# A change to a kernel

A Trainium2 kernel in raw Bass. Each change is traced through the code before it is run; then its result is given, and at the end why.

## The inputs

From the reference program:

~~~python
kernel_name = 'mk_adj_preln_d4_adj_r2_fb45a6'
~~~

The reference program's inputs, by name, type and shape:

~~~text
x: float32 [8, 1024, 128]
adj: int32 [8, 1024, 1024]
L0_gnn_W: float32 [256, 128]
L0_gnn_b: float32 [128]
L1_gnn_W_msg: float32 [128, 128]
L1_gnn_W_upd: float32 [128, 128]
L1_gnn_bias: float32 [128]
L2_gnn_W: float32 [128, 128]
L2_gnn_a: float32 [1, 256]
L3_gnn_W: float32 [128, 128]
L3_gnn_a: float32 [1, 256]
~~~

## The kernel

This version passes the check below. Parts that the changes do not touch are left out, as marked.

~~~python
from contextlib import ExitStack
import numpy as np
import concourse.bass as bass
from concourse import mybir
DT = mybir.dt
ALU = mybir.AluOpType
ACT = mybir.ActivationFunctionType
AX = mybir.AxisListType
B, N, C = 8, 1024, 128
# ... lines 10 to 21 stand in the diff
CODE = 128
HALF = N // 2
SLOPE = 0.2
EPS = 1e-5
# ... lines 26 to 32 stand in the diff
    x_v = x.rearrange("b (t p) c -> b p t c", p=P)
    out_v = out.rearrange("b (t p) c -> b p t c", p=P)
    adj_v = adj.rearrange("b (t p) m -> b p t m", p=P)
    table = [nc.dram_tensor(f"h0_table{i}", [ROWS, C], f32, kind="Internal").ap() for i in range(2)]
    ctx = ExitStack()
    with ctx:
        def sb(name, shape, dt=f32):
            return ctx.enter_context(nc.sbuf_tensor(name, shape, dt))
# ... lines 41 to 44 left out
        ident = sb("ident", [P, P])
        ident16 = sb("ident16", [P, P], f16)
        mask_pos = sb("mask_pos", [P, P], bf16)
        mask_neg = sb("mask_neg", [P, P], bf16)
# ... lines 49 to 64 stand in the diff
        adj_s = sb("adj_s", [P, T, N], f16)
        adj_l = sb("adj_l", [P, 4, N], f16)
        adj_t = [sb(f"adj_t{i}", [P, T, N], f16) for i in range(2)]
# ... lines 68 to 79 stand in the diff
        one_hot = [sb(f"one_hot{i}", [P, T, HALF], f16) for i in range(2)]
        h0_hi, h0_lo = sb("h0_hi", [P, T, C], f16), sb("h0_lo", [P, T, C], f16)
        picked = sb("picked", [P, N])
        ones16 = sb("ones16", [P, P], f16)
        upper = sb("upper", [P, P], f16)
# ... lines 85 to 88 left out
        e_s = [sb(f"e_s{i}", [P, T, HALF]) for i in range(2)]
        e_two = sb("e_two", [P, 2, HALF])
        rel = e_two[:, :, :].rearrange("p a n -> p (a n)")
# ... lines 92 to 114 stand in the diff
        t0 = sb("t0", [P, T])
        var = sb("var", [P, T])
        degsum = [sb(f"degsum{i}", [P, T]) for i in range(2)]
# ... lines 118 to 124 left out
        row = sb("row", [P, N], bf16)
        least = sb("least", [P, 1])
# ... lines 127 to 133 stand in the diff
        ps_t = [ps(f"ps_t{i}", [P, N], f16) for i in range(2)]
        ps_zb = ps_z[0:6, 1, :].bitcast(bf16)
# ... lines 136 to 138 left out
        s_wt = sem("s_wt")
        s_wc = sem("s_wc")
        s_wsd = sem("s_wsd")
        s_wsc = sem("s_wsc")
        s_zero = sem("s_zero")
        s_xl = sem("s_xl")
        s_xs = sem("s_xs")
        s_adj = sem("s_adj")
        s_lead = [sem(f"s_lead{i}") for i in range(2)]
        s_lt = sem("s_lt")
        s_at = sem("s_at")
        s_code = sem("s_code")
        s_codes = sem("s_codes")
        s_coded = sem("s_coded")
        s_h0d = sem("s_h0d")
# ... lines 154 to 156 left out
        s_upto = sem("s_upto")
        s_cnt = sem("s_cnt")
        s_rank = sem("s_rank")
        s_hot = sem("s_hot")
        s_pick = sem("s_pick")
        s_picked = sem("s_picked")
        s_gate = sem("s_gate")
        s_h0 = sem("s_h0")
        s_tab = sem("s_tab")
# ... lines 166 to 171 left out
        s_p0 = sem("s_p0")
# ... lines 173 to 182 left out
        s_mask = sem("s_mask")
# ... lines 184 to 190 left out
        s_peak = sem("s_peak")
# ... lines 192 to 194 left out
        s_o = sem("s_o")
# ... lines 196 to 198 left out
        s_mean, s_meanc = sem("s_mean"), sem("s_meanc")
        s_y = sem("s_y")
        s_out = sem("s_out")
        s_chain = sem("s_chain")
        block = ctx.enter_context(nc.Block())
        units = iter(range(2 * RANKS))
        UNITS_AT = {}
        for place, n in PLACES.items():
            UNITS_AT[place] = [u for _, u in zip(range(n), units)]
        def over_graphs(eng, lead0, body, last):
            lead0()
            body(0, 0, None)
            with eng.Fori(0, (B - 2) // 2) as k:
                body(2 * k + 1, 1, 2 * k)
                body(2 * k + 2, 0, 2 * k + 1)
            body(B - 1, 1, B - 2)
            last()
# ... lines 216 to 222 stand in the diff
            for dst, src in ((b0_s, b0), (b1_s, b1)):
                sp.dma_start(dst[:, :], src.rearrange("(a c) -> a c", a=1).broadcast_to([P, C])).then_inc(s_w, 16)
# ... lines 225 to 244 stand in the diff
            def lead0():
# ... lines 246 to 266 stand in the diff
        @block.gpsimd
        def _(gp):
            G.iota(part_i[:, :], [[0, P]], base=0, channel_multiplier=1).then_inc(s_iota, 1)
            G.iota(group_i[:, :], [[-CODE, Q]], base=CODE * Q, channel_multiplier=0).then_inc(s_iota, 1)
            G.iota(member_i[:, :], [[-MEM, 32]], base=0, channel_multiplier=1).then_inc(s_iota, 1)
# ... lines 272 to 282 left out
            def gate():
                gp.sem_inc(s_gate, 1)
# ... lines 285 to 296 left out
            def pairs(b, i):
                if not (isinstance(b, int) and b == 0 and i < 2):
                    gp.wait_ge(s_lt, T * b + 2 * i - 2)
                    gate()
# ... lines 301 to 310 stand in the diff
                gp.wait_ge(s_tab, 32 * b + 32)
                gate()
                gp.wait_ge(s_idx, b + 1)
# ... lines 314 to 333 stand in the diff
            A_.activation(w3sd[:, :], ps_d[:, 2:4], ACT.Copy).then_inc(s_wsc, 1)
            def lead_tile(b, par, k):
                if k < T:
                    act.wait_ge(s_lt, T * b + k + 1)
                    A_.activation(adj_t[par][:, :, k * P:(k + 1) * P],
                                  ps_t[k % 2][:, :].rearrange("p (j n) -> p j n", j=T), ACT.Copy).then_inc(s_at, 1)
                if k > 0:
                    act.wait_ge(s_code, T * b + k)
                    if k > 2:
                        act.sem_inc(s_gate, 1)
                        act.wait_ge(s_coded, T * b + k - 2)
                    A_.activation(code_s[(k - 1) % 2][:, :], ps_t[(k - 1) % 2][:, :].bitcast(f32)[:, Q:2 * Q],
                                  ACT.Copy).then_inc(s_codes, 1)
# ... lines 347 to 365 stand in the diff
                A_.activation(h_t[:, :], ps_d[:, :], ACT.Relu).then_inc(s_htc, 1)
            def rows_of(n, value):
                act.wait_ge(s_spt, value)
                A_.activation(row[0:n, :], ps_zb[0:n, :], ACT.Copy).then_inc(s_row, 1)
# ... lines 370 to 373 left out
            def exps(d, layer, half, m):
# ... lines 375 to 382 left out
                A_.activation(e_s[half][:, m, :], ps_z[:, slot if one else 0, :], ACT.Exp, scale=k1,
                              bias=bias1[:, m:m + 1]).then_inc(s_e, 1)
# ... lines 385 to 388 left out
                A_.activation(e_two[:, slot, :], ps_z[:, slot if one else 1, :], ACT.Exp, scale=k2,
                              bias=bias2[:, m:m + 1]).then_inc(s_e, 1)
            def sums(d, layer, half):
                for n in range(T // 2):
                    q = half * (T // 2) + n
                    act.wait_ge(s_o, 16 * d + (layer - 2) * 8 + q + 1)
                    A_.activation(att[:, q, :], ps_d[:, (q % 2) * HALF:(q % 2) * HALF + C + 1], ACT.Copy)\
                      .then_inc(s_oc, 1)
# ... lines 397 to 456 stand in the diff
            def mark(ins):
                ins.then_inc(s_chain, 1)
                done[0] += 1
            def step(ins):
                mark(ins)
                dve.wait_ge(s_chain, done[0])
            def clear():
                dve.wait_ge(s_chain, done[0])
# ... lines 465 to 476 stand in the diff
            mark(V.memset(keep[:, :, 0:1], 0.0))
            mark(V.memset(keep[:, :, 1:K8], 1.0))
            mark(V.tensor_copy(ident16[:, :], ident[:, :]))
            mark(V.tensor_copy(identb[:, :], ident[:, :]))
            mark(V.tensor_scalar(mask_pos[:, :], ident[:, :], MASK_GAIN, None, ALU.mult))
# ... lines 482 to 494 stand in the diff
            def norm(src, dst):
                for t in range(T):
                    mark(V.bn_stats(st[:, t, :], src[:, t, :]))
                dve.wait_ge(s_chain, done[0])
# ... lines 499 to 507 left out
                for t in range(T - 1):
                    mark(V.tensor_scalar(dst[:, t, :], src[:, t, :], mv[:, t, 0:1], y0[:, t:t + 1],
                                         ALU.subtract, ALU.mult))
# ... lines 511 to 531 stand in the diff
                                       ALU.is_gt, ALU.mult).then_inc(s_coded, 1)
                dve.wait_ge(s_coded, T * b + t + 1)
                dve.sem_inc(s_gate, 1)
                for r in range(ROUNDS):
                    step(V.max(top[:, t, 8 * r:8 * r + 8], code[:, :]))
                    if r < ROUNDS - 1:
                        step(V.match_replace(code[:, :], top[:, t, 8 * r:8 * r + 8], code[:, :], 0.0))
            def indices(b, par):
# ... lines 540 to 553 left out
            def pooled(b, t):
                dve.wait_ge(s_rows[t % 2], 16 * SLOTS * (T // 2 * b + t // 2 + 1))
                V.tensor_reduce(pool[:, t, :], rows[t % 2][:, :, :].rearrange("p r c -> p c r"), AX.X, ALU.max)\
                 .then_inc(s_pool, 1)
            def rest_of_h0(b):
# ... lines 559 to 575 stand in the diff
                                None, ALU.is_equal).then_inc(s_hot, 1)
            def first_hot(b, par):
                dve.wait_ge(s_rank, 2 * T * (b + 1))
                hot(b, par, 0)
                hot(b, par, 1)
            def take(b, par, u):
                half = slice(u % 2 * HALF, (u % 2 + 1) * HALF)
                dve.wait_ge(s_pick, 2 * RANKS * b + u + 1)
                if u < 2:
                    V.tensor_copy(picked[:, half], ps_a[:, u % 2, :]).then_inc(s_picked, 1)
                else:
                    V.tensor_tensor(picked[:, half], picked[:, half], ps_a[:, u % 2, :], ALU.max).then_inc(s_picked, 1)
                if u + 2 < 2 * RANKS:
                    hot(b, par, u + 2)
# ... lines 590 to 601 stand in the diff
                dve.wait_ge(s_xs, 16 * d + 16)
                mark(V.scalar_tensor_tensor(x_s[:, :, :], upd[:, :, :], 0.0, x_s[:, :, :], ALU.max, ALU.add))
                dve.wait_ge(s_chain, done[0])
            def normed(d, layer):
                norm(x_s, h).then_inc(s_h, 1)
                dve.wait_ge(s_chain, done[0])
            def message_parts(d):
                dve.wait_ge(s_hi, d + 1)
                V.tensor_tensor(rest[:, :, :], ps_z[:, :, :].rearrange("p a (t c) -> p (a t) c", t=T // 2), hi[:, :, :],
                                ALU.subtract).then_inc(s_rest, 1)
                dve.wait_ge(s_mid, d + 1)
                V.tensor_tensor(lo[:, :, :], rest[:, :, :], mid[:, :, :], ALU.subtract).then_inc(s_lo, 1)
# ... lines 614 to 627 left out
            def parts(col, dst, at):
                step(V.tensor_copy(dst[:, :, at], col))
                step(V.tensor_tensor(left[:, :], col, dst[:, :, at], ALU.subtract))
                step(V.tensor_copy(dst[:, :, at + 1], left[:, :]))
                return V.tensor_tensor(dst[:, :, at + 2], left[:, :], dst[:, :, at + 1], ALU.subtract)
# ... lines 633 to 651 stand in the diff
                    step(V.tensor_scalar(left[:, :], att[:, :, C], 0.0, None, ALU.is_equal))
                    step(V.tensor_tensor(rsum[:, :], att[:, :, C], left[:, :], ALU.add))
# ... lines 654 to 669 left out
            def layer3_peaks(d):
# ... lines 671 to 690 left out
                dve.wait_ge(s_chain, done[0])
                step(parts(ucol[:, :], split6, 0))
                parts(vcol[:, :], split6, 3).then_inc(s_sp, 1)
            def layer3_end(d):
                attended(d, 3)
# ... lines 696 to 702 stand in the diff
                    else:
                        i.then_inc(s_y, 1)
                dve.wait_ge(s_chain, done[0])
# ... lines 706 to 774 stand in the diff
        def _(pe):
            mm = nc.tensor.matmul
# ... lines 777 to 786 stand in the diff
                    last = nc.tensor.transpose(dst(t), src[:, t, :], ident[:, :])
# ... lines 788 to 790 left out
            def to_z(t):
# ... lines 792 to 799 stand in the diff
                    if not (isinstance(b, int) and T * b + k < 2):
                        pe.wait_ge(s_coded, T * b + k - 1)
                    for j in range(T):
                        last = nc.tensor.transpose(ps_t[k % 2][:, j * P:(j + 1) * P],
                                                   adj_l[:, k % 4, j * P:(j + 1) * P], ident16[:, :])
                    last.then_inc(s_lt, 1)
                if k > 0:
                    n = k - 1
                    codes = ps_t[n % 2][:, :].bitcast(f32)
                    pe.wait_ge(s_at, T * b + n + 1)
                    for j in range(T):
                        at = adj_t[par][:, j, n * P:(n + 1) * P]
                        mm(codes[:, 32 * j:32 * j + 32], at, weigh[:, :], start=True, stop=True)
# ... lines 813 to 835 stand in the diff
                    if q == 0:
                        pe.wait_ge(s_hot, 2 * RANKS * b + u + 1)
                        if not (isinstance(b, int) and b == 0 and u < 2):
                            pe.wait_ge(s_picked, 2 * RANKS * b + u - 1)
                    for j in (2 * q, 2 * q + 1):
                        for k, part_k in enumerate((h0_hi, h0_lo)):
                            last = mm(ps_a[:, u % 2, :], part_k[:, j, :], one_hot[u % 2][:, j, :],
# ... lines 843 to 845 left out
            def picks(b, place):
                for u in UNITS_AT[place]:
                    pick(b, u)
            def layer0(d, par):
                pe.wait_ge(s_pool, T * d + T)
                pe.wait_ge(s_h0d, 64 * d + 64)
                transposes(h0_d, to_d)
                transposes(pool, to_z).then_inc(s_pt, 1)
                pe.wait_ge(s_h0t, d + 1)
                pe.wait_ge(s_poolt, d + 1)
                for t in range(T):
                    mm(to_d(t), h_t[:, t * P:(t + 1) * P], w0_s[:, 0, :], start=True, stop=False)
                    last = mm(to_d(t), pool_t[:, t * P:(t + 1) * P], w0_s[:, 1, :], start=False, stop=True)
                last.then_inc(s_p0, 1)
# ... lines 860 to 867 left out
            def layer1_in(d):
                h_transposes(d, 1)
                project(to_z, w1m_s[:, :]).then_inc(s_hm, 1)
                project(to_d, w1u_s[:, :]).then_inc(s_up, 1)
            def layer1(d):
                pe.wait_ge(s_adj, 16 * d + 16)
                pe.wait_ge(s_lo, d + 1)
                for j in range(T):
                    for i in range(T):
                        for k, part_k in enumerate((hi, mid, lo)):
                            last = mm(to_z(j), adj_s[:, i, j * P:(j + 1) * P], part_k[:, i, :],
                                      start=(i == 0 and k == 0), stop=(i == T - 1 and k == 2))
                last.then_inc(s_msg, 1)
# ... lines 881 to 891 left out
            def unit(par, slot, gain, sel, row, half, m):
                at = slice(half * HALF, (half + 1) * HALF)
                mm(ps_z[:, slot, :], sel[:, :], row[:, at], start=True, stop=False)
                mm(ps_z[:, slot, :], gain[:, :], mask[par][:, m, at], start=False, stop=True).then_inc(s_z, 1)
            def sums(d, layer, half, n):
# ... lines 897 to 902 left out
                for m in range(T):
# ... lines 904 to 910 stand in the diff
                for u in range(2 * T):
                    if u >= 2:
# ... lines 913 to 921 stand in the diff
                    sums(d, 2, 1, n)
            def layer3(d, par, b, g):
# ... lines 924 to 926 left out
                for half in range(2):
# ... lines 928 to 933 stand in the diff
                for u in range(2 * T):
# ... lines 935 to 937 left out
                    unit(par, 0, mask_pos, sel_a, row, u // T, u % T)
# ... lines 939 to 948 stand in the diff
                    sums(d, 3, 1, n)
                pe.wait_ge(s_oc, 16 * d + 15)
                for m in range(T):
                    last = mm(ps_d[:, 0:C], inv_n[:, :], vmat[:, m, 0:C], start=(m == 0), stop=(m == T - 1))
# ... lines 953 to 970 stand in the diff
            def body(b, par, d):
                more = not (isinstance(b, int) and b == B - 1)
# ... lines 973 to 979 stand in the diff
                        lead_tile(b + 1, 1 - par, k)
            def lead0():
# ... lines 982 to 999 left out
~~~

## The check

Each version is built for the chip and then run in the instruction-level simulator with its race detector on. The run must end, and the outputs must be finite and agree with the reference within bounds. A version can fail by a data race, a semaphore race, a deadlock, NaN or inf, wrong values, a read of memory that it has not written, or a refusal by the build. The simulator fills memory that was never written with NaN and refuses most reads of bytes that still belong to an earlier tile.

## Change 1, to the kernel above

~~~diff
--- before.py
+++ after.py
@@ -10,12 +10,11 @@
 P = 128
 T = N // P
 S = 25
-SLOTS = 18
+SLOTS = 22
 RANKS = S - SLOTS
 SCALE = 4096.0
 ROUNDS = (SLOTS + 7) // 8
 K8 = 8 * ROUNDS
-SPLIT = 4
 MEM = 4
 Q = N // MEM
 PAT = 2 ** MEM
@@ -26,7 +25,7 @@
 FP8_BIG = 2.0 ** 15
 MASK_GAIN = 2.0 ** 85
 ROWS = Q * PAT + 1
-PLACES = {"norm2": 1, "layer2": 4, "norm3": 1, "peaks": 0, "layer3": 8}
+PLACES = {"norm3": 2, "peaks": 2, "layer3": 2 * RANKS - 4}
 def build(nc, x, adj, w0, b0, w1m, w1u, b1, w2, a2, w3, a3, out):
     f32, f16, bf16, i32, u32, fp8 = DT.float32, DT.float16, DT.bfloat16, DT.int32, DT.uint32, DT.float8e5
     V, A_, G = nc.vector, nc.scalar, nc.gpsimd
@@ -49,16 +48,13 @@
         identb = sb("identb", [P, P], bf16)
         group = sb("group", [P, Q], f16)
         weigh = sb("weigh", [P, 32], f16)
-        weigh_f = sb("weigh_f", [P, 32])
-        first_row = sb("first_row", [P, P], f16)
         keep = sb("keep", [P, T, K8])
         sel_a = sb("sel_a", [P, P], bf16)
         sel_b = sb("sel_b", [P, P], bf16)
         inv_n = sb("inv_n", [P, P])
-        zrow = sb("zrow", [1, C])
         w0_s = sb("w0_s", [P, 2, C])
-        w1m_s, w1u_s, w2_s, w3_s = (sb(n, [P, C]) for n in ("w1m_s", "w1u_s", "w2_s", "w3_s"))
-        w2t, w3t = sb("w2t", [P, C]), sb("w3t", [P, C])
+        w1m_s, w1u_s, w2_s = (sb(n, [P, C]) for n in ("w1m_s", "w1u_s", "w2_s"))
+        w3t = sb("w3t", [P, C])
         a2_s, a3_s = sb("a2_s", [P, 2]), sb("a3_s", [P, 2])
         w2sd, w3sd = sb("w2sd", [P, 2]), sb("w3sd", [P, 2])
         b0_s, b1_s = sb("b0_s", [P, C]), sb("b1_s", [P, C])
@@ -68,12 +64,11 @@
         mask = [sb(f"mask{i}", [P, T, N], fp8) for i in range(2)]
         x_lead = sb("x_lead", [P, T, C])
         x_s = sb("x_s", [P, T, C])
-        subsets0 = sb("subsets0", [P, PAT, C])
+        subsets = sb("subsets", [P, PAT, C])
         code_s = [sb(f"code_s{i}", [P, Q]) for i in range(2)]
         code = sb("code", [P, Q])
         top = sb("top", [P, T, K8])
         topi = sb("topi", [P, T, K8], i32)
-        cum = sb("cum", [P, T, K8])
         idx = [sb(f"idx{i}", [P, T, K8], u32) for i in range(2)]
         rows = [sb(f"rows{i}", [P, SLOTS, C]) for i in range(2)]
         pool = sb("pool", [P, T, C])
@@ -92,23 +87,28 @@
         def in_e(i, k, dt=f32):
             flat = e_s[i][:, :, :].rearrange("p t n -> p (t n)").bitcast(dt)
             return flat[:, k * N:(k + 1) * N].rearrange("p (t c) -> p t c", t=T)
-        subsets = [subsets0[:, :, :], e_s[1][:, 0:2 * N // HALF, :].rearrange("p t n -> p (t n)").rearrange("p (r c) -> p r c", r=PAT)]
         setup = in_e(1, 3).rearrange("p t c -> p (t c)")
+        w3_s = setup[:, 7 * P:8 * P]
+        w2t = in_e(1, 2)[:, 0, :]
+        weigh_f = in_e(1, 2)[:, 1, 0:32]
+        zrow = in_e(1, 2)[0:1, 2, :]
         part, upper_f, member = (setup[:, k * P:(k + 1) * P] for k in range(3))
         part_i, member_i = (setup[:, k * P:(k + 1) * P].bitcast(i32) for k in (3, 4))
         member, member_i = member[:, 0:32], member_i[:, 0:32]
         group_i = setup[:, 5 * P:5 * P + Q].bitcast(i32)
         h0_d = in_e(0, 0)
         h0_r = in_e(0, 2)
-        upto = [in_e(0, 6 + i, f16).rearrange("p t c -> p (t c)") for i in range(2)]
+        upto = [in_e(0, j, f16).rearrange("p t c -> p (t c)") for j in range(T)]
         pool_t = in_e(0, 1).rearrange("p t c -> p (t c)")
         upd = in_e(1, 0)
         rest = in_e(1, 1)
+        mean_s = upd[:, 0, :]
         hi, mid, lo = (in_e(1, k, bf16) for k in (4, 5, 6))
         def in_h(k):
             flat = h[:, :, :].rearrange("p t c -> p (t c)").bitcast(i32)
             return flat[:, k * T * K8:(k + 1) * T * K8].rearrange("p (t k) -> p t k", t=T)
         subset, count, over, less = (in_h(k) for k in range(4))
+        cum = in_h(4).bitcast(f32)
         st = sb("st", [P, T, 6])
         mv = sb("mv", [P, T, 2])
         y0 = sb("y0", [P, T])
@@ -127,7 +127,6 @@
         wmax, zmax, peak, ucol, vcol, empty = (sb(n, [P, T]) for n in
                                                ("wmax", "zmax", "peak", "ucol", "vcol", "empty"))
         rsum = sb("rsum", [P, T])
-        mean_s = sb("mean_s", [P, C])
         ps_d = ps("ps_d", [P, N])
         ps_z = ps("ps_z", [P, 2, HALF])
         ps_a = ps("ps_a", [P, 2, HALF])
@@ -216,7 +215,7 @@
         @block.sync
         def _(sp):
             for dst, src in ((w0_s[:, :, :], w0.rearrange("(k p) c -> p k c", p=P)), (w1m_s[:, :], w1m),
-                             (w1u_s[:, :], w1u), (w2_s[:, :], w2), (w3_s[:, :], w3)):
+                             (w1u_s[:, :], w1u), (w2_s[:, :], w2), (w3_s, w3)):
                 sp.dma_start(dst, src).then_inc(s_w, 16)
             for dst, src in ((a2_s, a2), (a3_s, a3)):
                 sp.dma_start(dst[:, :], src.rearrange("a (k c) -> (a c) k", k=2), allow_slow_non_contiguous=True).then_inc(s_w, 16)
@@ -225,20 +224,17 @@
             def lead(b):
                 sp.wait_ge(s_h0, 2 * b)
                 sp.dma_start(x_lead[:, :, :], x[b].rearrange("(p t) c -> p t c", t=T)).then_inc(s_xl, 16)
-            def put_table(b, par):
-                for g in range(2):
-                    sp.wait_ge(s_h0, 2 * b + g + 1)
-                    sp.dma_start(table[par][0:Q * PAT, :].rearrange("(p g r) c -> g p (r c)", g=2, r=PAT)[g],
-                                 subsets[g]).then_inc(s_tab, 16)
+            def put_table(b, par, g):
+                sp.wait_ge(s_h0, 2 * b + g + 1)
+                sp.dma_start(table[par][0:Q * PAT, :].rearrange("(p g r) c -> g p (r c)", g=2, r=PAT)[g],
+                             subsets[:, :, :]).then_inc(s_tab, 16)
             def h0_back(dst, par, done):
                 single = table[par][0:Q * PAT, :].rearrange("(t a r) c -> r a t c", a=P // MEM, r=PAT)
                 for m in range(MEM):
                     sp.dma_start(dst[m:P:MEM], single[PAT // 2 >> m]).then_inc(done, 16)
-            def dense_in(d, par):
+            def dense_in(d):
                 sp.wait_ge(s_out, 16 * d + 16)
                 sp.dma_start(x_s[:, :, :], x_v[d]).then_inc(s_xs, 16)
-                sp.wait_ge(s_tab, 32 * d + 32)
-                h0_back(h0_d, par, s_h0d)
             def dense_out(d):
                 sp.wait_ge(s_y, d + 1)
                 sp.dma_start(out_v[d], x_s[:, :, :]).then_inc(s_out, 16)
@@ -246,21 +242,33 @@
                 sp.sem_inc(s_out, 16)
                 sp.wait_ge(s_const, 1)
                 for i in range(2):
-                    sp.dma_start(table[i][Q * PAT:ROWS, :], zrow[:, :]).then_inc(s_zero, 16)
+                    sp.dma_start(table[i][Q * PAT:ROWS, :], zrow).then_inc(s_zero, 16)
                 lead(0)
-                put_table(0, 0)
+                put_table(0, 0, 0)
+                put_table(0, 0, 1)
             def body(b, par, d):
+                more = not (isinstance(b, int) and b == B - 1)
+                if more:
+                    lead(b + 1)
                 if d is not None:
-                    dense_in(d, 1 - par)
+                    dense_in(d)
                 sp.wait_ge(s_tab, 32 * b + 32)
+                if not (isinstance(b, int) and b == 0):
+                    sp.wait_ge(s_p0, b)
                 h0_back(h0_r, par, s_h0r)
-                if not (isinstance(b, int) and b == B - 1):
-                    lead(b + 1)
-                    put_table(b + 1, 1 - par)
+                if more:
+                    put_table(b + 1, 1 - par, 0)
+                if d is not None:
+                    sp.wait_ge(s_o, 16 * d + 12)
+                else:
+                    sp.wait_ge(s_cnt, 2 * T * b + 2 * T)
+                h0_back(h0_d, par, s_h0d)
+                if more:
+                    put_table(b + 1, 1 - par, 1)
                 if d is not None:
                     dense_out(d)
             def last():
-                dense_in(B - 1, 1)
+                dense_in(B - 1)
                 dense_out(B - 1)
             over_graphs(sp, lead0, body, last)
             sp.wait_ge(s_out, 16 * B + 16)
@@ -301,10 +309,6 @@
                 load_pair(b, i)
             def body(b, par, d):
                 more = not (isinstance(b, int) and b == B - 1)
-                if d is not None:
-                    gp.wait_ge(s_peak, d)
-                    gate()
-                    gp.dma_start(adj_s[:, :, :], adj_v[d]).then_inc(s_adj, 16)
                 if more:
                     pairs(b + 1, 0)
                     pairs(b + 1, 1)
@@ -314,20 +318,22 @@
                 gate()
                 for t in range(T):
                     gather(b, par, t)
-                    if more and t in (1, 2):
-                        pairs(b + 1, t + 1)
+                    if more and t in (2, 3):
+                        pairs(b + 1, t)
+                    if t == 5:
+                        if d is not None:
+                            gp.wait_ge(s_peak, d + 1)
+                            gate()
+                        gp.dma_start(adj_s[:, :, :], adj_v[b]).then_inc(s_adj, 16)
             def lead0():
                 gp.wait_ge(s_zero, 32)
                 for i in range(4):
                     pairs(0, i)
-            def last():
-                gp.wait_ge(s_peak, B - 1)
-                gp.dma_start(adj_s[:, :, :], adj_v[B - 1]).then_inc(s_adj, 16)
-            over_graphs(gp, lead0, body, last)
+            over_graphs(gp, lead0, body, lambda: None)
         @block.scalar
         def _(act):
             act.wait_ge(s_wt, 2)
-            A_.activation(w2t[:, :], ps_d[:, 0:P], ACT.Copy).then_inc(s_wc, 1)
+            A_.activation(w2t, ps_d[:, 0:P], ACT.Copy).then_inc(s_wc, 1)
             A_.activation(w3t[:, :], ps_d[:, P:2 * P], ACT.Copy).then_inc(s_wc, 1)
             act.wait_ge(s_wsd, 2)
             A_.activation(w2sd[:, :], ps_d[:, 0:2], ACT.Copy).then_inc(s_wsc, 1)
@@ -347,19 +353,19 @@
             def first_part(b, par):
                 act.wait_ge(s_h0r, 64 * b + 64)
                 A_.activation(h0_hi[:, :, :], h0_r, ACT.Copy, scale=SCALE).then_inc(s_h0hi, 1)
-            def ranks(b, par, tiles):
-                for j in tiles:
-                    if j == 0:
-                        act.wait_ge(s_at, T * b + T)
-                        act.sem_inc(s_gate, 1)
-                    A_.activation(mask[par][:, j, :], adj_t[par][:, j, :], ACT.Copy, scale=FP8_BIG, bias=-FP8_BIG,
-                                  saturate=False, accum_out=degsum[par][:, j:j + 1]).then_inc(s_mask, 1)
-                    if j < T - 1:
-                        act.wait_ge(s_upto, (T - 1) * b + j + 1)
+            def masks(b, par):
+                act.wait_ge(s_at, T * b + T)
+                act.sem_inc(s_gate, 1)
+                for m in range(T):
+                    A_.activation(mask[par][:, m, :], adj_t[par][:, m, :], ACT.Copy, scale=FP8_BIG, bias=-FP8_BIG,
+                                  saturate=False, accum_out=degsum[par][:, m:m + 1]).then_inc(s_mask, 1)
+            def ranks(b, par):
+                for j in range(T):
+                    act.wait_ge(s_upto, (T - 1) * b + min(j + 1, T - 1))
                     act.wait_ge(s_mask, T * b + j + 1)
                     for half in range(2):
                         act.wait_ge(s_cnt, 2 * T * b + 2 * j + half + 1)
-                        A_.activation(adj_t[par][:, j, half * HALF:(half + 1) * HALF], ps_t[half][:, :].bitcast(f32),
+                        A_.activation(adj_t[par][:, j, half * HALF:(half + 1) * HALF], ps_a[:, half, :],
                                       ACT.Copy).then_inc(s_rank, 1)
             def relu_t(d, layer):
                 act.wait_ge(s_ht, 3 * d + layer)
@@ -397,60 +403,67 @@
             def attention(d, layer, b, par):
                 for m in range(T):
                     exps(d, layer, 0, m)
-                    if m in (1, 5) and b is not None and (layer == 2 or m < 6):
-                        lead_tile(b, par, (2 if layer == 2 else 6) + m // 4)
+                    if m in (1, 5) and b is not None and layer == 2:
+                        lead_tile(b, par, 3 + m // 4)
                 for m in range(T):
                     exps(d, layer, 1, m)
-                    if b is not None and (m == 1 or m == 5 and layer == 2):
-                        lead_tile(b, par, (4 if layer == 2 else 8) + m // 4)
+                    if m in (1, 5) and b is not None and layer == 2:
+                        lead_tile(b, par, 5 + m // 4)
                     if m % 2 == 1:
                         n = m // 2
                         act.wait_ge(s_o, 16 * d + (layer - 2) * 8 + n + 1)
                         A_.activation(att[:, n, :], ps_d[:, (n % 2) * HALF:(n % 2) * HALF + C + 1], ACT.Copy)\
                           .then_inc(s_oc, 1)
                 sums(d, layer, 1)
-            def dense(d, b, par, g):
-                gpar = None if g is None else (g % 2 if isinstance(g, int) else 1 - par)
+            def dense(d, b, par, g, gpar):
                 act.wait_ge(s_pt, d + 1)
                 A_.activation(h_t[:, :], ps_d[:, :], ACT.Copy).then_inc(s_h0t, 1)
                 if g is not None:
-                    ranks(g, gpar, range(0, SPLIT))
+                    first_part(g, gpar)
+                if b is not None:
+                    lead_tile(b, par, 0)
+                    lead_tile(b, par, 1)
                 relu_t(d, 1)
                 act.wait_ge(s_hm, d + 1)
                 A_.activation(hi[:, :, :], ps_z[:, :, :], ACT.Copy).then_inc(s_hi, 1)
                 act.wait_ge(s_rest, d + 1)
                 A_.activation(mid[:, :, :], rest[:, :, :], ACT.Copy).then_inc(s_mid, 1)
+                if b is not None:
+                    lead_tile(b, par, 2)
                 if g is not None:
-                    ranks(g, gpar, range(SPLIT, T))
-                if b is not None:
-                    lead_tile(b, par, 0)
-                    lead_tile(b, par, 1)
+                    masks(g, gpar)
+                    ranks(g, gpar)
                 relu_t(d, 2)
                 vmats(d, 2)
                 rows_of(3, 3 * d + 1)
                 attention(d, 2, b, par)
+                if b is not None:
+                    lead_tile(b, par, 7)
                 act.wait_ge(s_neg, d + 1)
                 A_.activation(upd[:, :, :], upd[:, :, :], ACT.Exp).then_inc(s_exp, 1)
                 relu_t(d, 3)
                 vmats(d, 3)
                 rows_of(3, 3 * d + 2)
+                if b is not None:
+                    lead_tile(b, par, 8)
                 rows_of(6, 3 * d + 3)
                 attention(d, 3, b, par)
                 act.wait_ge(s_mean, d + 1)
-                A_.activation(mean_s[:, :], ps_d[:, 0:C], ACT.Copy).then_inc(s_meanc, 1)
+                A_.activation(mean_s, ps_d[:, 0:C], ACT.Copy).then_inc(s_meanc, 1)
             def body(b, par, d):
                 more = not (isinstance(b, int) and b == B - 1)
-                first_part(b, par)
                 if d is not None:
-                    dense(d, b + 1 if more else None, 1 - par, b)
+                    dense(d, b + 1 if more else None, 1 - par, b, par)
                 else:
-                    ranks(b, par, range(T))
+                    first_part(b, par)
+                    masks(b, par)
+                    ranks(b, par)
                     for k in range(T + 1):
                         lead_tile(b + 1, 1 - par, k)
             def lead0():
                 for k in range(T + 1):
                     lead_tile(0, 0, k)
-            over_graphs(act, lead0, body, lambda: dense(B - 1, None, None, None))
+            over_graphs(act, lead0, body, lambda: dense(B - 1, None, None, None, None))
         @block.vector
         def _(dve):
             done = [0]
@@ -465,12 +478,11 @@
                 dve.sem_clear(s_chain)
                 done[0] = 0
             dve.wait_ge(s_iota, 8)
-            mark(V.memset(zrow[:, :], 0.0))
+            mark(V.memset(zrow, 0.0))
             mark(V.memset(inv_n[:, :], 1.0 / N))
             mark(V.memset(vmat[:, :, C:C + 1], 1.0))
             mark(V.memset(row[:, :], 0.0))
             mark(V.tensor_copy(part[:, :], part_i[:, :]))
-            mark(V.tensor_copy(group[:, :], group_i[:, :]))
             mark(V.tensor_copy(member[:, :], member_i[:, :]))
             mark(V.tensor_copy(upper[:, :], upper_f[:, :]))
             mark(V.memset(ones16[:, :], 1.0))
@@ -482,13 +494,14 @@
             mark(V.tensor_scalar(mask_neg[:, :], ident[:, :], -MASK_GAIN, None, ALU.mult))
             dve.wait_ge(s_chain, done[0])
             mark(V.tensor_scalar(sel_a[:, :], part[:, :], 3.0, None, ALU.is_lt))
+            mark(V.scalar_tensor_tensor(group[:, :], part[:, :].rearrange("p (a n) -> p a n", a=1).broadcast_to([P, 2, P]), 1.0,
+                                        group_i, ALU.is_lt, ALU.mult))
             step(V.tensor_scalar(sel_b[:, :], part[:, :], 3.0, None, ALU.is_ge))
-            mark(V.tensor_scalar(first_row[:, :], part[:, :], 1.0, None, ALU.is_lt))
-            step(V.tensor_scalar(weigh_f[:, :], member[:, :], 0.0, 24.0, ALU.is_equal, ALU.mult))
+            step(V.tensor_scalar(weigh_f, member[:, :], 0.0, 24.0, ALU.is_equal, ALU.mult))
             for m in range(1, MEM):
                 step(V.tensor_scalar(weigh[:, :], member[:, :], float(m), 16.0 + (PAT // 2 >> m), ALU.is_equal, ALU.mult))
-                step(V.tensor_tensor(weigh_f[:, :], weigh_f[:, :], weigh[:, :], ALU.add))
-            step(V.tensor_copy(weigh[:, :], weigh_f[:, :]))
+                step(V.tensor_tensor(weigh_f, weigh_f, weigh[:, :], ALU.add))
+            step(V.tensor_copy(weigh[:, :], weigh_f))
             step(V.scalar_tensor_tensor(sel_b[:, :], part[:, :], 6.0, sel_b[:, :], ALU.is_lt, ALU.mult))
             V.memset(left[:, :], 0.0).then_inc(s_const, 1)
             dve.wait_ge(s_w, 16 * 9)
@@ -511,21 +524,22 @@
                 t = T - 1
                 return V.tensor_scalar(dst[:, t, :], src[:, t, :], mv[:, t, 0:1], y0[:, t:t + 1],
                                        ALU.subtract, ALU.mult)
-            def lead(b, par):
+            def lead_norm(b):
                 dve.wait_ge(s_xl, 16 * b + 16)
                 step(norm(x_lead, x_lead))
-                if not (isinstance(b, int) and b == 0):
-                    dve.wait_ge(s_tab, 32 * b)
-                for g in range(2):
-                    sub = subsets[g]
-                    mark(V.memset(sub[:, 0, :], 0.0))
-                    for m in range(MEM):
-                        mark(V.tensor_scalar(sub[:, PAT // 2 >> m, :], x_lead[:, MEM * g + m, :], 0.0, None, ALU.max))
-                    dve.wait_ge(s_chain, done[0])
-                    step(V.tensor_tensor(sub[:, 3, :], sub[:, 1, :], sub[:, 2, :], ALU.max))
-                    step(V.tensor_tensor(sub[:, 5:8, :], sub[:, 1:4, :], sub[:, 4:5, :].broadcast_to([P, 3, C]), ALU.max))
-                    V.tensor_tensor(sub[:, 9:16, :], sub[:, 1:8, :], sub[:, 8:9, :].broadcast_to([P, 7, C]), ALU.max)\
-                     .then_inc(s_h0, 1)
+            def lead_subsets(b, g):
+                if g == 1 or not (isinstance(b, int) and b == 0):
+                    dve.wait_ge(s_tab, 32 * b + 16 * g)
+                    dve.sem_inc(s_gate, 1)
+                mark(V.memset(subsets[:, 0, :], 0.0))
+                for m in range(MEM):
+                    mark(V.tensor_scalar(subsets[:, PAT // 2 >> m, :], x_lead[:, MEM * g + m, :], 0.0, None, ALU.max))
+                dve.wait_ge(s_chain, done[0])
+                step(V.tensor_tensor(subsets[:, 3, :], subsets[:, 1, :], subsets[:, 2, :], ALU.max))
+                step(V.tensor_tensor(subsets[:, 5:8, :], subsets[:, 1:4, :], subsets[:, 4:5, :].broadcast_to([P, 3, C]),
+                                     ALU.max))
+                V.tensor_tensor(subsets[:, 9:16, :], subsets[:, 1:8, :], subsets[:, 8:9, :].broadcast_to([P, 7, C]),
+                                ALU.max).then_inc(s_h0, 1)
             def tops(b, t):
                 dve.wait_ge(s_codes, T * b + t + 1)
                 V.scalar_tensor_tensor(code[:, :], ps_t[t % 2][:, :].bitcast(f32)[:, 0:Q], 0.0, code_s[t % 2][:, :],
@@ -559,17 +573,14 @@
                 dve.wait_ge(s_h0hi, b + 1)
                 V.scalar_tensor_tensor(h0_lo[:, :, :], h0_r, SCALE, h0_hi[:, :, :], ALU.mult, ALU.subtract)\
                  .then_inc(s_h0lo, 1)
-            def sums_upto(b, par, tiles):
-                for j in tiles:
+            def sums_upto(b, par):
+                dve.wait_ge(s_at, T * b + T)
+                for j in range(1, T):
                     if j == 1:
-                        dve.wait_ge(s_at, T * b + T)
                         V.tensor_copy(upto[1], adj_t[par][:, 0, :]).then_inc(s_upto, 1)
                     else:
-                        if j > 2:
-                            dve.wait_ge(s_cnt, 2 * T * b + 2 * (j - 1))
                         dve.wait_ge(s_upto, (T - 1) * b + j - 1)
-                        V.tensor_tensor(upto[j % 2], upto[(j - 1) % 2], adj_t[par][:, j - 1, :], ALU.add)\
-                         .then_inc(s_upto, 1)
+                        V.tensor_tensor(upto[j], upto[j - 1], adj_t[par][:, j - 1, :], ALU.add).then_inc(s_upto, 1)
             def hot(b, par, u):
                 rank, half = SLOTS + 1 + u // 2, u % 2
                 V.tensor_scalar(one_hot[u % 2][:, :, :], adj_t[par][:, :, half * HALF:(half + 1) * HALF], rank + 0.5,
@@ -590,12 +601,13 @@
             def takes(b, par, place):
                 for u in UNITS_AT[place]:
                     take(b, par, u)
-            def layer0(d):
+            def layer0_in(d):
                 dve.wait_ge(s_pt, d + 1)
                 dve.sem_inc(s_gate, 1)
                 dve.wait_ge(s_picked, 2 * RANKS * (d + 1))
                 V.scalar_tensor_tensor(pool_t, picked[:, :], 1.0 / SCALE, ps_z[:, :, :].rearrange("p a n -> p (a n)"),
                                        ALU.mult, ALU.max).then_inc(s_poolt, 1)
+            def layer0(d):
                 dve.wait_ge(s_p0, d + 1)
                 step(V.tensor_tensor(upd[:, :, :], ps_d[:, :].rearrange("p (t c) -> p t c", t=T),
                                      b0_s[:, None, :].broadcast_to([P, T, C]), ALU.add))
@@ -633,19 +645,13 @@
             def logits(d, layer):
                 dve.wait_ge(s_pv, 2 * d + layer - 1)
                 step(V.tensor_copy(sd[:, :, :], ps_z[:, 0, 0:2 * T].rearrange("p (t k) -> p t k", k=2)))
-            def combine(d, layer, b, g, par):
+            def combine(d, layer, beside):
                 for u in range(2 * T):
                     half, m = u // T, u % T
                     dve.wait_ge(s_e, 64 * d + (layer - 2) * 32 + 2 * u + 2)
                     V.tensor_tensor(e_s[half][:, m, :], e_s[half][:, m, :], e_two[:, u % 2, :],
                                     ALU.min if layer == 2 else ALU.max).then_inc(s_em, 1)
-                    if b is not None and u % 4 == 1 and (layer == 2 or u < 12):
-                        tops(b, (1 if layer == 2 else 5) + u // 4)
-                    if g is not None:
-                        per = 4 if layer == 2 else 2
-                        at = UNITS_AT[f"layer{layer}"]
-                        if u % per == per - 1 and u // per < len(at):
-                            take(g, par, at[u // per])
+                    beside(u)
             def attended(d, layer):
                 dve.wait_ge(s_oc, 16 * d + (layer - 1) * 8)
                 if layer == 2:
@@ -696,7 +702,7 @@
                 step(V.tensor_tensor(x_s[:, :, :], att[:, :, 0:C], x_s[:, :, :], ALU.add))
                 dve.wait_ge(s_meanc, d + 1)
                 for t in range(T):
-                    i = V.scalar_tensor_tensor(x_s[:, t, :], mean_s[:, :], empty[:, t:t + 1], x_s[:, t, :],
+                    i = V.scalar_tensor_tensor(x_s[:, t, :], mean_s, empty[:, t:t + 1], x_s[:, t, :],
                                                ALU.mult, ALU.add)
                     if t < T - 1:
                         mark(i)
@@ -706,69 +712,98 @@
             def body(b, par, d):
                 more = not (isinstance(b, int) and b == B - 1)
                 nxt = b + 1 if more else None
-                rest_of_h0(b)
+                def beside2(u):
+                    if u == 0:
+                        first_hot(b, par)
+                    if more and u % 4 == 1:
+                        tops(nxt, 2 + u // 4)
+                    if u == 6:
+                        pooled(b, 2)
+                def beside3(u):
+                    if u < len(UNITS_AT["peaks"]):
+                        take(b, par, UNITS_AT["peaks"][u])
+                    if u >= 6 and u % 4 == 2 and u // 4 - 1 < len(UNITS_AT["layer3"]):
+                        take(b, par, UNITS_AT["layer3"][u // 4 - 1])
+                    if more and u == 3:
+                        tops(nxt, T - 1)
+                    if u == 5:
+                        pooled(b, 5)
+                    if more and u == 8:
+                        indices(nxt, 1 - par)
+                    if more and u == 12:
+                        lead_subsets(nxt, 0)
                 if d is None:
-                    sums_upto(b, par, range(1, T))
+                    rest_of_h0(b)
+                    sums_upto(b, par)
                     first_hot(b, par)
                     for u in range(2 * RANKS):
                         take(b, par, u)
+                    lead_norm(nxt)
                     for t in range(T):
                         tops(nxt, t)
                         if t >= 3:
                             pooled(b, t - 3)
+                    indices(nxt, 1 - par)
+                    lead_subsets(nxt, 0)
                     pooled(b, T - 3)
+                    lead_subsets(nxt, 1)
+                    pooled(b, T - 2)
                 else:
+                    layer0_in(d)
+                    if more:
+                        lead_norm(nxt)
                     layer0(d)
-                    sums_upto(b, par, range(1, SPLIT + 1))
+                    rest_of_h0(b)
                     normed(d, 1)
-                    message_parts(d)
-                    sums_upto(b, par, range(SPLIT + 1, T))
-                    first_hot(b, par)
-                    layer1(d, 1 - par)
                     if more:
                         tops(nxt, 0)
+                    message_parts(d)
+                    if more:
+                        tops(nxt, 1)
+                    sums_upto(b, par)
                     pooled(b, 0)
+                    layer1(d, 1 - par)
                     normed(d, 2)
-                    takes(b, par, "norm2")
                     pooled(b, 1)
                     layer2_logits(d)
-                    combine(d, 2, nxt, b, par)
-                    pooled(b, 2)
+                    combine(d, 2, beside2)
+                    pooled(b, 3)
                     layer2_end(d)
                     normed(d, 3)
+                    if more:
+                        tops(nxt, 6)
                     takes(b, par, "norm3")
-                    pooled(b, 3)
+                    pooled(b, 4)
                     layer3_peaks(d)
-                    takes(b, par, "peaks")
-                    pooled(b, 4)
-                    combine(d, 3, nxt, b, par)
-                    pooled(b, 5)
+                    combine(d, 3, beside3)
+                    if more:
+                        lead_subsets(nxt, 1)
+                    pooled(b, 6)
                     layer3_end(d)
-                if more:
-                    indices(nxt, 1 - par)
-                    lead(nxt, 1 - par)
-                pooled(b, T - 2)
                 pooled(b, T - 1)
                 clear()
             def lead0():
                 for t in range(T):
                     tops(0, t)
                 indices(0, 0)
-                lead(0, 0)
+                lead_norm(0)
+                lead_subsets(0, 0)
+                lead_subsets(0, 1)
                 clear()
             def finish():
                 d = B - 1
+                layer0_in(d)
                 layer0(d)
                 normed(d, 1)
                 message_parts(d)
                 layer1(d, 1)
                 normed(d, 2)
                 layer2_logits(d)
-                combine(d, 2, None, None, 0)
+                combine(d, 2, lambda u: None)
                 layer2_end(d)
                 normed(d, 3)
                 layer3_peaks(d)
-                combine(d, 3, None, None, 0)
+                combine(d, 3, lambda u: None)
                 layer3_end(d)
             over_graphs(dve, lead0, body, finish)
         @block.tensor
@@ -777,10 +812,10 @@
             pe.wait_ge(s_w, 16 * 9)
             pe.wait_ge(s_const, 1)
             nc.tensor.transpose(ps_d[:, 0:P], w2_s[:, :], ident[:, :]).then_inc(s_wt, 1)
-            nc.tensor.transpose(ps_d[:, P:2 * P], w3_s[:, :], ident[:, :]).then_inc(s_wt, 1)
+            nc.tensor.transpose(ps_d[:, P:2 * P], w3_s, ident[:, :]).then_inc(s_wt, 1)
             pe.wait_ge(s_wc, 2)
-            mm(ps_d[:, 0:2], w2t[:, :], a2_s[:, :], start=True, stop=True).then_inc(s_wsd, 1)
-            mm(ps_d[:, 2:4], w3_s[:, :], a3_s[:, :], start=True, stop=True).then_inc(s_wsd, 1)
+            mm(ps_d[:, 0:2], w2t, a2_s[:, :], start=True, stop=True).then_inc(s_wsd, 1)
+            mm(ps_d[:, 2:4], w3_s, a3_s[:, :], start=True, stop=True).then_inc(s_wsd, 1)
             pe.wait_ge(s_wsc, 2)
             def transposes(src, dst):
                 for t in range(T):
@@ -792,8 +827,6 @@
                 return ps_z[:, t // 4, (t % 4) * P:(t % 4 + 1) * P]
             def lead_tile(b, par, k):
                 if k < T:
-                    if k < 2 and not (isinstance(b, int) and b == 0):
-                        pe.wait_ge(s_rank, 2 * T * b)
                     if k % 2 == 0:
                         i = k // 2
                         pe.wait_ge(s_lead[i % 2], 32 * b + 16 * (i // 2) + 16)
@@ -813,23 +846,22 @@
                     for j in range(T):
                         at = adj_t[par][:, j, n * P:(n + 1) * P]
                         mm(codes[:, Q + 32 * j:Q + 32 * j + 32], at, weigh[:, :], start=True, stop=False)
-                        last = mm(codes[:, Q + 32 * j:Q + 32 * j + 32], first_row[:, :], group[:, 32 * j:32 * j + 32],
+                        last = mm(codes[:, Q + 32 * j:Q + 32 * j + 32], ones16[:, :], group[:, 32 * j:32 * j + 32],
                                   start=False, stop=True)
                     last.then_inc(s_code, 1)
-            def count(b, par, tiles):
-                for j in tiles:
+            def count(b, par):
+                if not (isinstance(b, int) and b == 0):
+                    pe.wait_ge(s_picked, 2 * RANKS * b)
+                for j in range(T):
                     if j > 0:
                         pe.wait_ge(s_upto, (T - 1) * b + j)
                     for half in range(2):
                         at = slice(half * HALF, (half + 1) * HALF)
-                        dst = ps_t[half][:, :].bitcast(f32)
                         if j > 0:
                             pe.wait_ge(s_rank, 2 * T * b + 2 * (j - 1) + half + 1)
-                        else:
-                            pe.wait_ge(s_coded, T * b + T)
-                        last = mm(dst, upper[:, :], adj_t[par][:, j, at], start=True, stop=(j == 0))
+                        last = mm(ps_a[:, half, :], upper[:, :], adj_t[par][:, j, at], start=True, stop=(j == 0))
                         if j > 0:
-                            last = mm(dst, ones16[:, :], upto[j % 2][:, at], start=False, stop=True)
+                            last = mm(ps_a[:, half, :], ones16[:, :], upto[j][:, at], start=False, stop=True)
                         last.then_inc(s_cnt, 1)
             def pick(b, u, quarters=range(4)):
                 for q in quarters:
@@ -904,7 +936,7 @@
                     last = mm(ps_d[:, (q % 2) * HALF:(q % 2) * HALF + C + 1], e_s[half][:, m, n * P:(n + 1) * P],
                               vmat[:, m, :], start=(m == 0), stop=(m == T - 1))
                 last.then_inc(s_o, 1)
-            def layer2(d, par, b, g):
+            def layer2(d, par, b):
                 attention_in(d, 2, w2_s[:, :], w2sd[:, :])
                 part_rows(3 * d + 1, split3, 3)
                 pe.wait_ge(s_vm, 2 * d + 1)
@@ -913,9 +945,7 @@
                         pe.wait_ge(s_e, 64 * d + 2 * (u - 1))
                     unit(par, u % 2, mask_neg, sel_a, row, u // T, u % T)
                     if b is not None and u % 4 == 1:
-                        lead_tile(b, par, 2 + u // 4)
-                    if g is not None and u // 4 < len(UNITS_AT["layer2"]):
-                        pick(g, UNITS_AT["layer2"][u // 4], (u % 4,))
+                        lead_tile(b, par, 3 + u // 4)
                     if u >= T + 1 and u % 2 == 1:
                         sums(d, 2, 0, (u - T) // 2)
                 for n in range(T // 2):
@@ -928,6 +958,8 @@
                     last = mm(ps_d[:, half * HALF:(half + 1) * HALF], sel_a[:, :],
                               row[:, half * HALF:(half + 1) * HALF], start=True, stop=True)
                 last.then_inc(s_rb, 1)
+                if b is not None:
+                    lead_tile(b, par, T)
                 if g is not None:
                     picks(g, "peaks")
                 part_rows(3 * d + 3, split6, 6)
@@ -939,10 +971,8 @@
                     if u >= 1:
                         pe.wait_ge(s_e, e)
                     unit(par, 1, mask_pos, sel_b, row, u // T, u % T)
-                    if b is not None and u % 4 == 1 and u < 12:
-                        lead_tile(b, par, 6 + u // 4)
-                    if g is not None and u // 2 < len(UNITS_AT["layer3"]):
-                        pick(g, UNITS_AT["layer3"][u // 2], (2 * (u % 2), 2 * (u % 2) + 1))
+                    if g is not None and u >= 2 and (u - 2) // 4 < len(UNITS_AT["layer3"]):
+                        pick(g, UNITS_AT["layer3"][(u - 2) // 4], ((u - 2) % 4,))
                     if u >= T + 1 and u % 2 == 1:
                         sums(d, 3, 0, (u - T) // 2)
                 for n in range(T // 2):
@@ -953,18 +983,18 @@
                 last.then_inc(s_mean, 1)
             def dense(d, par, b, g):
                 layer0(d, par)
-                if g is not None:
-                    count(g, 1 - par, range(0, SPLIT))
-                layer1_in(d)
-                if g is not None:
-                    count(g, 1 - par, range(SPLIT, T))
-                layer1(d)
                 if b is not None:
                     lead_tile(b, par, 0)
                     lead_tile(b, par, 1)
+                layer1_in(d)
+                if b is not None:
+                    lead_tile(b, par, 2)
+                layer1(d)
                 if g is not None:
-                    picks(g, "norm2")
-                layer2(d, par, b, g)
+                    count(g, 1 - par)
+                layer2(d, par, b)
+                if b is not None:
+                    lead_tile(b, par, 7)
                 if g is not None:
                     picks(g, "norm3")
                 layer3(d, par, b, g)
@@ -973,7 +1003,7 @@
                 if d is not None:
                     dense(d, 1 - par, b + 1 if more else None, b)
                 else:
-                    count(b, par, range(T))
+                    count(b, par)
                     for u in range(2 * RANKS):
                         pick(b, u)
                     for k in range(T + 1):
~~~

### Trace

1. Hunks in order.
- Constants: `SLOTS` 18→22, so `RANKS` 7→3; `SPLIT` goes; `PLACES` becomes norm3 2, peaks 2, layer3 2.
- Buffers: `w3_s`, `w2t`, `weigh_f`, `zrow` become views of `e_s[1]`; one `subsets` replaces two; `upto` gets T views of `e_s[0]`; `mean_s` sits in `upd`, `cum` in `h`.
- SP: `lead(b+1)` goes first, the table is put in two halves, and the `h0_d` load moves behind `s_o` or `s_cnt`.
- Pool: the `adj_s` load goes behind gather 5; pairs 2 and 3 go behind gathers 2 and 3 instead of 1 and 2.
- ACT: `masks` and `ranks` split; rank copies read `ps_a`; lead tiles move.
- DVE: `group` is masked by partition, `lead` is split, `sums_upto` loses its `s_cnt` wait, `combine` takes a callback.
- PE: `count` goes to `ps_a`, the `s_rank` wait of `lead_tile` goes, and lead tiles and picks move.

2. Do the units still add up? `RANKS` is 3, so there are 6 units: norm3 gets 0 and 1, peaks 2 and 3, layer3 4 and 5. `ROUNDS` is (22+7)//8 = 3, as before, so `K8` stays 24 and covers 22 slots. In layer 3, PE picks unit 4 at u = 2..5 and unit 5 at 6..9, and DVE takes them at u = 6 and 10. The counts close.

3. Do the setup views collide? `setup` is 1024 floats, used in 128-blocks 0 to 2 (`part`, `upper_f`, `member`), 3 and 4 (the iotas), 5 and 6 (`group_i`) and 7 (`w3_s`). `in_e(1, 2)` holds `w2t`, `weigh_f` and `zrow` in three separate blocks. `hi` later covers bytes 8192 to 10239, where they lie. It is written only after `s_hm` of graph 0, behind gathers that start after `gp.wait_ge(s_zero, 32)`, so the zero-row DMA has finished.

4. Is the new `group` operand sound? `part` is the partition number in every column, so `is_lt 1.0` times `group_i` leaves row 0 only; `ones16` as stationary operand then gives what `first_row` gave. In0 is [P,2,P] against [P,256]. The element counts agree, and the kernel already mixes such shapes (`hi` from `ps_z`). The wait on `s_chain` before it covers `part`.

5. Do the `upto` views overlap live data? Each is 2048 bytes: `upto[1]` is the second half of `h0_d`, 2 and 3 are `pool_t`, 4 and 5 are `h0_r`. In a body with d, DVE has passed `s_pt` (`h0_d` read), `s_p0` (`pool_t` read) and `rest_of_h0` (`h0_r` read) before `sums_upto`. In the other direction the next `h0_d` load waits for `s_o` 16d+12, which is layer 3's fourth half-0 sum, so `e_s[0]` is finished with. In body 0 it waits for `s_cnt` 16, all counts. `h0_r` of graph b waits for `s_p0` b. All ordered.

6. `mean_s` in `upd`: ACT writes it after `s_mean`, whose matmuls follow every layer 3 sum on PE, so `e_s[1]` is no longer read. `cum` is the fifth block of 192 words in `h`, ending at 960 of 1024.

7. Table halves: `lead_subsets(b, 1)` waits for `s_tab` 32b+16, the first half of graph b stored, and `lead_subsets(b, 0)` for 32b. `put_table` waits for `s_h0` 2b+g+1. SP issues half 0, then `h0_d`, then half 1. In a middle body DVE makes half 0 at u = 12 of layer 3, and half 1 after `combine`; neither waits for a later SP command. `ps_a` is shared by `count` and `pick`: `count` waits for `s_picked` 6b, and a pick waits for `s_hot`, which follows `s_rank`. Closed.

8. The moved pair loads: does body 0 still advance? Pool now runs gather 0, 1, 2, and only then `if more and t in (2, 3): pairs(b + 1, t)`. Before, pair 2 followed gather 1. `rows` has two buffers, so gather 2 rewrites `rows[0]` and has to follow `pooled(0, 0)`, which reads it and raises `s_pool`. The body of `gather` is left out; without such a wait the rewrite would race with the reduce.

9. When does DVE reach `pooled(0, 0)` in body 0? The branch `d is None` runs `tops(nxt, t)` for each t and `if t >= 3: pooled(b, t - 3)`. So `pooled(0, 0)` comes after `tops(1, 3)`, which waits `dve.wait_ge(s_codes, T * b + t + 1)` = 8+4 = 12.

10. Who raises `s_codes` to 12? Graph 0 gives 8, and ACT's `lead_tile(1, 1, k)` adds one per k from 1, so the twelfth comes at k = 4. That call begins with `act.wait_ge(s_lt, T * b + k + 1)` = 13, tile 4 of graph 1 transposed. PE's `lead_tile` at k = 4 is even: i = 2, and it waits for `s_lead[0]` ≥ 32·1 + 16·1 + 16 = 64. Graph 0's pairs 0 and 2 give 32, graph 1's pair 0 gives 48, and 64 needs graph 1's pair 2. PE's codes for tile 3 also stand after that wait.

11. The ring: pair 2 of graph 1 stands behind gather 2 on Pool; gather 2 needs `pooled(0, 0)`; that stands behind `tops(1, 3)`; that needs `s_codes` 12; ACT needs `s_lt` 13; PE needs pair 2. Can anything else load it? `pairs(b + 1, 0)` and `pairs(b + 1, 1)` give tiles 0 to 3 only. With the old t = 1, pair 2 needed just `s_lt` 10 and no pooled tile, so the ring was open there.

12. Do steady bodies share it? There DVE runs `pooled(b, 0)` after `sums_upto` and needs only tops 0 and 1, so pair 2 arrives before PE's tile 4 at u = 5 of layer 2. Pair 3 follows gather 3, which needs `pooled(b, 1)`, before layer 2's logits. Only the peeled first body closes the ring.

13. `adj_s` behind gather 5: `s_peak` d+1 precedes `combine` 3, and pooled tiles 3 and 4 come before the peaks. No further cycle.

14. Weighing: growth is `rows` +4096 bytes against roughly 3200 freed; the total cannot be formed. The ring in body 0 is independent of timing, given that gather 2 waits for the first pooled tile, which two buffers demand. The forecast is that Pool, DVE, ACT and PE stop in the first body, waiting on each other. The remaining doubt is the unseen `gather`.

Verdict before the run: it deadlocks (chance of passing: 9 in 100).

### Result

The version deadlocked.

~~~text
DeadlockException: Deadlock detected!
simulate(): machine quiescent with 7 timeline(s) still parked — deadlock:
  Core 0: ACT waits for PE, PE waits for PL, PL waits for DVE, DVE waits for ACT.
  The program has branches, so an instruction said to be still to come may never run.
  Core 0: ACT is stuck at I-2702 (Activation, kernel.py:344): s_lt (Sem113) is 12 and must be >= 13. PE I-7758 (Matmult, kernel.py:836) would add 1, but comes 8 instructions after I-7750, where PE is stuck; 19 more instructions would add to it.
  Core 0: PE is stuck at I-7750 (EventSemaphore, just before kernel.py:836): s_lead0 (Sem111) is 48 and must be >= 64. PL I-450 (DMACopy, kernel.py:294) would add 16, but comes 46 instructions after I-381, where PL is stuck; 4 more instructions would add to it.
  Core 0: PL is stuck at I-381 (EventSemaphore, just before kernel.py:302): s_pool (Sem134) is 0 and must be >= 1. DVE I-4747 (TensorReduce, kernel.py:570) would add 1, but comes 8 instructions after I-4733, where DVE is stuck; 31 more instructions would add to it.
  Core 0: DVE is stuck at I-4733 (TensorScalarPtr, kernel.py:545): s_codes (Sem116) is 11 and must be >= 12. ACT I-2706 (Activation, kernel.py:351) would add 1, but comes 2 instructions after I-2702, where ACT is stuck; 20 more instructions would add to it.
  Core 0: SP is stuck at I-79 (DMACopy, kernel.py:229): s_h0 (Sem129) is 2 and must be >= 3. DVE I-4859 (TensorTensor, kernel.py:541) would add 1, but comes 72 instructions after I-4733, where DVE is stuck; 5 more instructions would add to it.
~~~

## Trying a fix

Steps 8 to 11 found this fault. The message shows the same ring: PL waits for `s_pool` 1, DVE for `s_codes` 12, ACT for `s_lt` 13 and PE for `s_lead0` 64. `pooled(0, 0)` must precede `tops(1, 3)`, so the peeled body's reduces move up one tile, which keeps the moved pair loads.

~~~diff
--- before.py
+++ after.py
@@ -742,9 +742,8 @@
                     for t in range(T):
                         tops(nxt, t)
-                        if t >= 3:
-                            pooled(b, t - 3)
+                        if t >= 2:
+                            pooled(b, t - 2)
                     indices(nxt, 1 - par)
                     lead_subsets(nxt, 0)
-                    pooled(b, T - 3)
                     lead_subsets(nxt, 1)
                     pooled(b, T - 2)
~~~

`tops(1, 2)` needs only tiles up to 3, so `pooled(0, 0)` now frees gather 2 and pair 2 before `tops(1, 3)`, and `pooled(0, 1)` frees gather 3 and pair 3 before `tops(1, 5)`. Each tile is still reduced once, in order, and no reduce waits for a gather behind a later reduce. The main risk is a race in the steady bodies, which the deadlock hid; the printed waits there appear to close, so passing is likelier than not. Chance of passing: 80 in 100.

The patched version passed the check.

The run confirms that the ring is gone and that body 0 and the steady bodies pass the check; the patched version was not run on a chip. The patch cures the fault and keeps the moved pair loads. In return, `tops(1, 3)` now also waits behind gather 0's rows. By the printed waits only tile 0's reduce had to move. Setting Pool's lines back to `t in (1, 2)` with `pairs(b + 1, t + 1)` would be another place. Neither was tested.

## Why change 1 failed

The rule comes from the code's own waits: work that frees a slot must not stand behind work that needs a load queued after that slot's next use. The earlier passing kernel had the same reduce order, under `if t >= 3:`. What protected it was pair 2 following gather 1, which needs no pooled tile. A chip would hang too: the Trainium skill's page on debugging hangs lists unsatisfiable semaphore waits as a cause of hangs (not run).

The trace in hindsight. The deciding steps are 8 to 11. Step 8 rested on the left-out `gather`, inferring its wait from two `rows` buffers; the message's stuck wait on `s_pool` settles that doubt. Step 13 relies on where `s_peak` is raised, which is not printed. Step 14's freed 3200 bytes recount correctly, and since the program was built and run, the space doubt is settled too. Step 12's claim about steady bodies was not reached by the failing run; the patched version, with only body 0's order repaired, passed, which agrees with it.

To carry over. When a load is moved behind a later step of a buffer ring, follow in every body, the peeled ones included, which consumer frees that slot, and check that no work needing the moved load, directly or through other engines, stands before that consumer in its engine's order.
